# A change to a kernel

A Trainium2 kernel in Tile. Each change is traced through the code before it is run; then its result is given, and at the end why.

## The inputs

The reference program's inputs, by name, type and shape:

~~~text
x: float32 [4, 512, 512]
ctx_1024: float32 [4, 512, 256]
L0_attn_Wqkv_w: float32 [4096, 512]
L0_attn_Wqkv_b: float32 [4096]
L0_attn_lambda_q1: float32 [128]
L0_attn_lambda_k1: float32 [128]
L0_attn_lambda_q2: float32 [128]
L0_attn_lambda_k2: float32 [128]
L0_attn_subln_w: float32 [256]
L0_attn_out_w: float32 [512, 2048]
L0_attn_out_b: float32 [512]
L0_xattn_in_proj_w: float32 [512, 256]
L0_xattn_conv_w: float32 [512, 1, 4]
L0_xattn_conv_b: float32 [512]
L0_xattn_x_proj_w: float32 [48, 512]
L0_xattn_dt_proj_w: float32 [512, 16]
L0_xattn_dt_proj_b: float32 [512]
L0_xattn_A_log: float32 [512, 16]
L0_xattn_D: float32 [512]
L0_ffn_sw1: float32 [256, 512]
L0_ffn_swg: float32 [256, 512]
L0_ffn_sw2: float32 [512, 256]
L0_ffn_rw1: float32 [16, 256, 128]
L0_ffn_rwg: float32 [16, 256, 128]
L0_ffn_rw2: float32 [16, 128, 256]
L0_ffn_Wg: float32 [16, 512]
L0_ffn_Wdown: float32 [128, 512]
L0_ffn_Wup: float32 [512, 128]
L0_ffn_biases: float32 [16]
~~~

## The kernel

This version passes the check below. Lines that stand in the diff are not repeated here, as marked.

~~~python
import math
from contextlib import ExitStack
import concourse.bass as bass
import concourse.tile as tile
from concourse import mybir
from concourse.masks import make_causal_mask, make_identity
from concourse._compat import with_exitstack
F32 = mybir.dt.float32
AF = mybir.ActivationFunctionType
ALU = mybir.AluOpType
AX = mybir.AxisListType
PSUM = bass.MemoryType.PSUM
DRAM = bass.MemoryType.DRAM
P = 128
B, S, HID = 4, 512, 512
NT = S // P
NH, NG, HD = 8, 4, 128
LAMBDA_INIT = 0.8 - 0.6 * math.exp(-0.3 * 1)
EPS = 1e-5
CTX, DI, NST, DTR, KC = 256, 512, 16, 16, 4
# ... lines 21 to 34 stand in the diff
    tc: tile.TileContext,
    x, xT, ctxT,
    wqkvT, bqkv, bv, lam4, subln, owT, ob,
    inT, convw, convb, xpT, dtT, dtb, alog, dskip,
    sw1T, swgT, sw2T, rw1T, rwgT, rw2T, wgT, wdT, wuT, gbias,
    out,
):
    nc = tc.nc
# ... lines 43 to 50 stand in the diff
    make_identity(nc, ident)
    mhalf = const.tile([P, NT], F32, tag="mhalf", name="mhalf")
    nc.gpsimd.memset(mhalf, -0.5)
    one = const.tile([P, 1], F32, tag="one", name="one")
    nc.gpsimd.memset(one, 1.0)
# ... lines 56 to 343 stand in the diff
                nc.tensor.transpose(pt[:, i * P : (i + 1) * P], res[b][:, i, c * P : (c + 1) * P], ident)
            nc.scalar.copy(x2T[:, c, :], pt)
        pl = ps_m.tile([P, S], F32, tag="mm", name="ps_gate")
        for i in range(NT):
            for c in range(4):
                nc.tensor.matmul(
                    pl[:, i * NE : (i + 1) * NE], lhsT=x2T[:, c, i * P : (i + 1) * P], rhs=w_g[:, c, :],
                    start=(c == 0), stop=(c == 3),
                )
        pr = small.tile([P, NT, NE], F32, tag="pr", name="pr")
        nc.scalar.activation(pr.rearrange("p i e -> p (i e)"), pl[:, : NT * NE], AF.Sigmoid)
        sc = small.tile([P, NT, NE], F32, tag="sc", name="sc")
        nc.vector.tensor_tensor(sc, pr, gb.unsqueeze(1).to_broadcast([P, NT, NE]), ALU.add)
        m8 = small.tile([P, NT, 8], F32, tag="m8", name="m8")
        rp = small.tile([P, NT, NE], F32, tag="rp", name="rp")
        for i in range(NT):
            nc.vector.max(out=m8[:, i, :], in_=sc[:, i, :])
            nc.vector.match_replace(
                out=rp[:, i, :], in_to_replace=m8[:, i, :], in_values=sc[:, i, :], imm_value=-3e38
# ... lines 363 to 436 stand in the diff
        a = np.asarray(a).reshape(-1, P, *shape)
        return np.swapaxes(a, 0, 1)
    d = {
        "x": i["x"],
        "xT": np.swapaxes(i["x"], 1, 2),
        "ctxT": np.swapaxes(i["ctx_1024"], 1, 2),
        "wqkvT": i["L0_attn_Wqkv_w"].T,
        "bqkv": cols(i["L0_attn_Wqkv_b"]),
        "bv": i["L0_attn_Wqkv_b"][3072:],
        "lam4": np.concatenate([i[f"L0_attn_lambda_{n}"] for n in ("q1", "k1", "q2", "k2")]),
        "subln": cols(i["L0_attn_subln_w"]),
        "owT": i["L0_attn_out_w"].T,
        "ob": i["L0_attn_out_b"],
        "inT": i["L0_xattn_in_proj_w"].T,
        "convw": cols(i["L0_xattn_conv_w"], KC),
        "convb": cols(i["L0_xattn_conv_b"]),
        "xpT": i["L0_xattn_x_proj_w"].T,
        "dtT": i["L0_xattn_dt_proj_w"].T,
        "dtb": cols(i["L0_xattn_dt_proj_b"]),
        "alog": cols(i["L0_xattn_A_log"], NST),
        "dskip": cols(i["L0_xattn_D"]),
        "sw1T": i["L0_ffn_sw1"].T,
        "swgT": i["L0_ffn_swg"].T,
        "sw2T": i["L0_ffn_sw2"].T,
        "rw1T": i["L0_ffn_rw1"].transpose(2, 0, 1),
        "rwgT": i["L0_ffn_rwg"].transpose(2, 0, 1),
        "rw2T": i["L0_ffn_rw2"].reshape(NE, LAT, 2, P).transpose(3, 0, 2, 1),
        "wgT": i["L0_ffn_Wg"].T,
        "wdT": i["L0_ffn_Wdown"].T,
        "wuT": i["L0_ffn_Wup"].T,
        "gbias": i["L0_ffn_biases"],
    }
    return {k: np.ascontiguousarray(v) for k, v in d.items()}
def kernel(**inputs):
    import numpy as _np
    import concourse.bacc as _bacc
    from concourse.bass_utils import run_bass_kernel_spmd as _run
    nc = _bacc.Bacc("TRN2", target_bir_lowering=False, num_devices=1)
    arrays, args = {}, []
    for name, a in _layout({k: _np.asarray(v) for k, v in inputs.items()}).items():
        arrays[f"in_{name}_dram"] = a
        args.append(
            nc.dram_tensor(f"in_{name}_dram", a.shape, mybir.dt.from_np(a.dtype), kind="ExternalInput").ap()
        )
    args.append(nc.dram_tensor("out_0_dram", (B, S, HID), F32, kind="ExternalOutput").ap())
    with tile.TileContext(nc) as tc:
        decoder_kernel(tc, *args)
    r = _run(nc, [arrays], core_ids=[0])
    return r.results[0]["out_0_dram"]
~~~

## The check

Each version is built for the chip and then run in the instruction-level simulator with its race detector on. The run must end, and the outputs must be finite and agree with the reference within bounds. A version can fail by a data race, a semaphore race, a deadlock, NaN or inf, wrong values, a read of memory that it has not written, or a refusal by the build. The simulator fills memory that was never written with NaN and refuses most reads of bytes that still belong to an earlier tile. Tile gives a tile its slot at its first write; tiles of one tag take their slots in the order in which the code first writes them, while other ready work may be reordered; a deadlock over slots is found when the kernel is built. The race detector takes semaphore waits and drains, with what follows from them, as order. Queue order serves between TensorE's matmuls and transposes, except in the row-tile case below; on another engine it does not order a compute instruction's write after an earlier compute instruction's read, whatever the distance. It also counts as data races, when nothing orders them, two engines on one PSUM bank and 32-partition quadrant, reads included; two matmuls from different row tiles of one tiling mode into one bank and quadrant; and two Pool instructions in which different Q7 cores both read or both write the same 16 partitions, the cores being counted from each operand's start partition. A wait on an engine's compute instruction covers its earlier compute instructions. Most reads of SBUF or PSUM bytes last written under another tensor's name are refused, padding included.

## Change 1, to the kernel above

~~~diff
--- before.py
+++ after.py
@@ -21,14 +21,23 @@
 ND = DI // P
 LAT, FH, NE, SCALE = 128, 256, 16, 2.5
 NEG = -1e30
-def interleave(main, n_main, side, n_side):
-    done = 0
-    for k, _ in enumerate(main):
-        while done < n_side and done * n_main < (k + 1) * n_side:
+AHEAD = 1200
+PER_UNIT, PER_EXPERT = 54 / 160, 18 / 40
+def hurried(tc, steps, ahead):
+    while True:
+        with tc.high_priority(offset=ahead):
+            try:
+                next(steps)
+            except StopIteration:
+                return
+        yield
+def beside(main, side, per_main):
+    owed = 0.0
+    for _ in main:
+        owed += per_main
+        while owed >= 1:
             next(side, None)
-            done += 1
-    for _ in side:
-        pass
+            owed -= 1
 @with_exitstack
 def decoder_kernel(
     ctx: ExitStack,
@@ -43,8 +52,16 @@
     const = ctx.enter_context(tc.tile_pool(name="const", bufs=1))
     small = ctx.enter_context(tc.tile_pool(name="small", bufs=4))
     dram = ctx.enter_context(tc.tile_pool(name="scratch", bufs=1, space=DRAM))
-    def load(pool, shape, src, tag, bufs=None):
-        t = pool.tile(shape, F32, tag=tag, name=tag, bufs=bufs)
+    sp = ctx.enter_context(tc.tile_pool(name="scan", bufs=1))
+    wk_ = ctx.enter_context(tc.tile_pool(name="work", bufs=2))
+    wp = ctx.enter_context(tc.tile_pool(name="weights", bufs=1))
+    ps_s = ctx.enter_context(tc.tile_pool(name="ps_s", bufs=3, space=PSUM))
+    ps_t = ctx.enter_context(tc.tile_pool(name="ps_t", bufs=1, space=PSUM))
+    ps_o = ctx.enter_context(tc.tile_pool(name="ps_o", bufs=1, space=PSUM))
+    ps_m = ctx.enter_context(tc.tile_pool(name="ps_m", bufs=2, space=PSUM))
+    ps_x = ctx.enter_context(tc.tile_pool(name="ps_x", bufs=1, space=PSUM))
+    def load(pool, shape, src, tag, name=None, bufs=None):
+        t = pool.tile(shape, F32, tag=tag, name=name or tag, bufs=bufs)
         nc.sync.dma_start(out=t, in_=src)
         return t
     ident = const.tile([P, P], F32, tag="ident", name="ident")
@@ -56,288 +73,281 @@
     res = [const.tile([P, NT, HID], F32, tag=f"res{b}", name=f"res{b}") for b in range(B)]
     bc_d = [dram.tile([2, NST, S], F32, tag=f"bc{b}", name=f"bc_d{b}") for b in range(B)]
     y_d = [dram.tile([P, ND, S], F32, tag=f"y{b}", name=f"y_d{b}") for b in range(B)]
+    w_dr = [dram.tile([NE, S], F32, tag=f"w{b}", name=f"w_dr{b}") for b in range(B)]
+    das = [const.tile([P, 2, S], F32, tag=f"da{k}", name=f"da{k}") for k in range(3)]
+    for t in das:
+        nc.gpsimd.memset(t[:, 1, 0:1], 0.0)
     def layernorm(src, dst):
         st = small.tile([P, NT, 6], F32, tag="ln_st", name="ln_st")
         mv = small.tile([P, NT, 2], F32, tag="ln_mv", name="ln_mv")
         ve = small.tile([P, NT], F32, tag="ln_ve", name="ln_ve")
         rs = small.tile([P, NT], F32, tag="ln_rs", name="ln_rs")
+        nb = small.tile([P, NT], F32, tag="ln_nb", name="ln_nb")
         for i in range(NT):
             nc.vector.bn_stats(out=st[:, i, :], in_=src[:, i, :])
             nc.vector.bn_aggr(out=mv[:, i, :], in_=st[:, i, :])
         nc.vector.tensor_scalar(ve, mv[:, :, 1], EPS, None, ALU.add)
         nc.gpsimd.tensor_tensor(rs, ve, mhalf, ALU.pow)
-        for i in range(NT):
-            nc.vector.tensor_scalar(
-                dst[:, i, :], src[:, i, :], mv[:, i, 0:1], rs[:, i : i + 1], ALU.subtract, ALU.mult
+        nc.vector.scalar_tensor_tensor(nb, mv[:, :, 0], -1.0, rs, ALU.mult, ALU.mult)
+        for i in range(NT):
+            nc.scalar.activation(
+                dst[:, i, :], src[:, i, :], AF.Identity, bias=nb[:, i : i + 1], scale=rs[:, i : i + 1]
             )
-    with ExitStack() as st_a:
-        cA = st_a.enter_context(tc.tile_pool(name="cA", bufs=1))
-        wp = st_a.enter_context(tc.tile_pool(name="wA", bufs=1))
-        ap2 = st_a.enter_context(tc.tile_pool(name="attn", bufs=2))
-        mp = st_a.enter_context(tc.tile_pool(name="scan", bufs=1))
-        ps_s = st_a.enter_context(tc.tile_pool(name="ps_s", bufs=2, space=PSUM))
-        ps_t = st_a.enter_context(tc.tile_pool(name="ps_t", bufs=1, space=PSUM))
-        ps_o = st_a.enter_context(tc.tile_pool(name="ps_o", bufs=1, space=PSUM))
-        ps_m = st_a.enter_context(tc.tile_pool(name="ps_m", bufs=2, space=PSUM))
-        def load_group(g):
-            q = slice(g * 512, (g + 1) * 512)
-            k = slice(2048 + g * 256, 2048 + (g + 1) * 256)
-            v = slice(3072 + g * 256, 3072 + (g + 1) * 256)
-            wk = load(wp, [P, 4, 256], wqkvT[:, k].rearrange("(c p) n -> p c n", p=P), "wk")
-            wv = load(wp, [P, 4, 256], wqkvT[:, v].rearrange("(c p) n -> p c n", p=P), "wv")
-            wq = load(wp, [P, 4, 512], wqkvT[:, q].rearrange("(c p) n -> p c n", p=P), "wq")
-            ow = load(wp, [P, 4, HID], owT[g * 512 : (g + 1) * 512, :].rearrange("(c p) n -> p c n", p=P), "ow")
-            return wq, wk, wv, ow
-        def load_xT(b):
-            return load(ap2, [P, 4, S], xT[b].rearrange("(c p) t -> p c t", p=P), "xT")
-        bq = load(cA, [P, 32], bqkv, "bq")
-        w0 = load_group(0)
-        xT0 = load_xT(0)
-        w_in = load(cA, [P, 2, DI], inT.rearrange("(c p) n -> p c n", p=P), "w_in")
-        cw = load(cA, [P, ND, KC], convw, "cw")
-        cb = load(cA, [P, ND], convb, "cb")
-        w_xp = load(cA, [P, ND, 48], xpT.rearrange("(c p) n -> p c n", p=P), "w_xp")
-        w_dt = load(cA, [DTR, DI], dtT, "w_dt")
-        db = load(cA, [P, ND], dtb, "db")
-        dsk = load(cA, [P, ND], dskip, "dsk")
-        a_neg = load(cA, [P, ND, NST], alog, "a_neg")
-        nc.scalar.activation(a_neg, a_neg, AF.Exp)
-        nc.vector.tensor_scalar(a_neg, a_neg, -1.0, None, ALU.mult)
-        bvb = load(cA, [P, NG * 256], bv.partition_broadcast(P), "bvb")
-        obb = load(mp, [P, HID], ob.partition_broadcast(P), "row", bufs=4)
-        sub = load(cA, [P, 2], subln, "sub")
-        nc.vector.tensor_scalar(sub, sub, 1.0 - LAMBDA_INIT, None, ALU.mult)
-        lt = load(mp, [P, 4 * HD], lam4.partition_broadcast(P), "row", bufs=4)
-        lt = lt.rearrange("p (a c d) -> p a c d", a=2, c=2)
-        lp = mp.tile([P, 2, HD], F32, tag="row", name="lp", bufs=4)
-        ls = cA.tile([P, 2], F32, tag="ls", name="ls")
-        nlam = cA.tile([P, 1], F32, tag="nlam", name="nlam")
-        nc.vector.tensor_tensor(lp, lt[:, :, 0, :], lt[:, :, 1, :], ALU.mult)
-        nc.vector.tensor_reduce(ls, lp, AX.X, ALU.add)
-        nc.scalar.activation(ls, ls, AF.Exp)
-        nc.vector.tensor_tensor(nlam, ls[:, 1:2], ls[:, 0:1], ALU.subtract)
-        nc.vector.tensor_scalar(nlam, nlam, -LAMBDA_INIT, None, ALU.add)
-        mask = cA.tile([P, P], F32, tag="mask", name="mask")
-        make_causal_mask(nc, mask, NEG)
+    def load_qkv(g):
+        q = slice(g * 512, (g + 1) * 512)
+        k = slice(2048 + g * 256, 2048 + (g + 1) * 256)
+        v = slice(3072 + g * 256, 3072 + (g + 1) * 256)
+        wk = load(wp, [P, 4, 256], wqkvT[:, k].rearrange("(c p) n -> p c n", p=P), "wk")
+        wv = load(wp, [P, 4, 256], wqkvT[:, v].rearrange("(c p) n -> p c n", p=P), "wv")
+        wq = load(wp, [P, 4, 512], wqkvT[:, q].rearrange("(c p) n -> p c n", p=P), "wq")
+        return wq, wk, wv
+    def load_ow(g):
+        return load(wp, [P, 4, HID], owT[g * 512 : (g + 1) * 512, :].rearrange("(c p) n -> p c n", p=P), "ow")
+    def load_xT(b):
+        return load(wk_, [P, 4, S], xT[b].rearrange("(c p) t -> p c t", p=P), "t8", "xT", bufs=1)
+    xT0 = load_xT(0)
+    w0 = load_qkv(0)
+    bq = load(const, [P, 32], bqkv, "bq")
+    w_in = load(const, [P, 2, DI], inT.rearrange("(c p) n -> p c n", p=P), "w_in")
+    cw = load(const, [P, ND, KC], convw, "cw")
+    cb = load(const, [P, ND], convb, "cb")
+    cT0 = load(sp, [P, 2, S], ctxT[0].rearrange("(c p) t -> p c t", p=P), "pair", "cT", bufs=2)
+    bvb = load(const, [P, NG * 256], bv.partition_broadcast(P), "bvb")
+    w_xp = load(const, [P, ND, 48], xpT.rearrange("(c p) n -> p c n", p=P), "w_xp")
+    w_dt = load(const, [DTR, DI], dtT, "w_dt")
+    db = load(const, [P, ND], dtb, "db")
+    dsk = load(const, [P, ND], dskip, "dsk")
+    a_neg = load(const, [P, ND, NST], alog, "a_neg")
+    nc.scalar.activation(a_neg, a_neg, AF.Exp)
+    nc.vector.tensor_scalar(a_neg, a_neg, -1.0, None, ALU.mult)
+    sub = load(const, [P, 2], subln, "sub")
+    nc.vector.tensor_scalar(sub, sub, 1.0 - LAMBDA_INIT, None, ALU.mult)
+    lt = load(sp, [P, 4 * HD], lam4.partition_broadcast(P), "xm", "lt", bufs=2)
+    lt = lt.rearrange("p (a c d) -> p a c d", a=2, c=2)
+    lp = sp.tile([P, 2, HD], F32, tag="xm", name="lp", bufs=2)
+    ls = const.tile([P, 2], F32, tag="ls", name="ls")
+    nlam = const.tile([P, 1], F32, tag="nlam", name="nlam")
+    nc.vector.tensor_tensor(lp, lt[:, :, 0, :], lt[:, :, 1, :], ALU.mult)
+    nc.vector.tensor_reduce(ls, lp, AX.X, ALU.add)
+    nc.scalar.activation(ls, ls, AF.Exp)
+    nc.vector.tensor_tensor(nlam, ls[:, 1:2], ls[:, 0:1], ALU.subtract)
+    nc.vector.tensor_scalar(nlam, nlam, -LAMBDA_INIT, None, ALU.add)
+    mask = const.tile([P, S], F32, tag="mask", name="mask")
+    nc.gpsimd.memset(mask[:, : S - P], 0.0)
+    make_causal_mask(nc, mask[:, S - P :], NEG)
+    obb = load(wk_, [P, HID], ob.partition_broadcast(P), "pT", "obb")
+    for b in range(B):
+        nc.sync.dma_start(out=res[b], in_=x[b].rearrange("(i p) d -> p i d", p=P))
+        nc.gpsimd.tensor_tensor(res[b], res[b], obb.unsqueeze(1).to_broadcast([P, NT, HID]), ALU.add)
+    qk_scale = HD ** -0.5
+    def project_T(dst, w, n, xTb, col):
+        ps = ps_m.tile([P, S], F32, tag="mm", name="ps_qk")
+        for c in range(4):
+            nc.tensor.matmul(
+                ps, lhsT=w[:, c, n * P : (n + 1) * P], rhs=xTb[:, c, :], start=(c == 0), stop=(c == 3)
+            )
+        nc.scalar.activation(dst, ps, AF.Identity, bias=bq[:, col : col + 1])
+    def attention():
+        for g in range(NG):
+            wq, wk, wv = w0 if g == 0 else load_qkv(g)
+            ow = load_ow(g)
+            for b in range(B):
+                xTb = xT0 if g == 0 and b == 0 else load_xT(b)
+                kT = wk_.tile([P, 2, S], F32, tag="kT", name="kT")
+                for c in range(2):
+                    project_T(kT[:, c, :], wk, c, xTb, 16 + g * 2 + c)
+                v = wk_.tile([P, NT, 256], F32, tag="v", name="v")
+                for i in range(NT):
+                    ps = ps_m.tile([P, S], F32, tag="mm", name="ps_v")
+                    for c in range(4):
+                        nc.tensor.matmul(
+                            ps[:, :256], lhsT=xTb[:, c, i * P : (i + 1) * P], rhs=wv[:, c, :],
+                            start=(c == 0), stop=(c == 3),
+                        )
+                    nc.vector.tensor_tensor(
+                        v[:, i, :], ps[:, :256], bvb[:, g * 256 : (g + 1) * 256], ALU.add
+                    )
+                yield
+                qTs = []
+                for hh in range(2):
+                    qT = wk_.tile([P, 2, S], F32, tag="qT", name="qT")
+                    for c in range(2):
+                        project_T(qT[:, c, :], wq, hh * 2 + c, xTb, (g * 2 + hh) * 2 + c)
+                    qTs.append(qT)
+                oTs = []
+                for hh in range(2):
+                    qT = qTs[hh]
+                    o = wk_.tile([P, NT, 256], F32, tag="o", name="o")
+                    ms = small.tile([P, NT], F32, tag="ms", name="ms")
+                    for i in range(NT):
+                        w = (i + 1) * P
+                        nm = small.tile([P, 2], F32, tag="nm", name="nm")
+                        sm = small.tile([P, 2], F32, tag="sm", name="sm")
+                        e = wk_.tile([P, 2, S], F32, tag="e", name="e")
+                        for c in range(2):
+                            s = ps_s.tile([P, S], F32, tag="s", name="s")
+                            nc.tensor.matmul(
+                                s[:, :w], lhsT=qT[:, c, i * P : w], rhs=kT[:, c, :w], start=True, stop=True
+                            )
+                            nc.vector.tensor_tensor_reduce(
+                                out=e[:, c, :w], in0=s[:, :w], in1=mask[:, S - w :], scale=-qk_scale, scalar=3e38,
+                                op0=ALU.add, op1=ALU.min, accum_out=nm[:, c : c + 1],
+                            )
+                            nc.scalar.activation(
+                                e[:, c, :w], e[:, c, :w], AF.Exp, bias=nm[:, c : c + 1], scale=-1.0,
+                                accum_out=sm[:, c : c + 1],
+                            )
+                        rl = small.tile([P, 2], F32, tag="rl", name="rl")
+                        cf = small.tile([P, 1], F32, tag="cf", name="cf")
+                        nc.vector.reciprocal(rl, sm)
+                        nc.vector.scalar_tensor_tensor(
+                            cf, sm[:, 0:1], nlam, rl[:, 1:2], ALU.mult, ALU.mult
+                        )
+                        nc.vector.scalar_tensor_tensor(
+                            e[:, 0, :w], e[:, 1, :w], cf, e[:, 0, :w], ALU.mult, ALU.add
+                        )
+                        pt = ps_t.tile([P, S], F32, tag="tr", name="pt")
+                        for j in range(i + 1):
+                            nc.tensor.transpose(
+                                pt[:, j * P : (j + 1) * P], e[:, 0, j * P : (j + 1) * P], ident
+                            )
+                        pT = wk_.tile([P, S], F32, tag="pT", name="pT")
+                        nc.scalar.copy(pT[:, :w], pt[:, :w])
+                        po = ps_o.tile([P, 256], F32, tag="po", name="po")
+                        for j in range(i + 1):
+                            nc.tensor.matmul(
+                                po, lhsT=pT[:, j * P : (j + 1) * P], rhs=v[:, j, :],
+                                start=(j == 0), stop=(j == i),
+                            )
+                        nc.scalar.activation(o[:, i, :], po, AF.Copy, scale=rl[:, 0:1])
+                        sq = wk_.tile([P, 256], F32, tag="sq", name="sq", bufs=1)
+                        nc.scalar.activation(sq, o[:, i, :], AF.Square, accum_out=ms[:, i : i + 1])
+                        yield
+                    rs = small.tile([P, NT], F32, tag="rs", name="rs")
+                    nc.vector.tensor_scalar(ms, ms, 1.0 / 256, EPS, ALU.mult, ALU.add)
+                    nc.gpsimd.tensor_tensor(rs, ms, mhalf, ALU.pow)
+                    for i in range(NT):
+                        nc.scalar.activation(o[:, i, :], o[:, i, :], AF.Copy, scale=rs[:, i : i + 1])
+                    oT = wk_.tile([P, 2, S], F32, tag="oT", name="oT")
+                    for c in range(2):
+                        pt = ps_t.tile([P, S], F32, tag="tr", name="pt_o")
+                        for i in range(NT):
+                            nc.tensor.transpose(
+                                pt[:, i * P : (i + 1) * P], o[:, i, c * P : (c + 1) * P], ident
+                            )
+                        nc.scalar.activation(oT[:, c, :], pt, AF.Copy, scale=sub[:, c : c + 1])
+                    oTs.append(oT)
+                for i in range(NT):
+                    ps = ps_m.tile([P, HID], F32, tag="mm", name="ps_out")
+                    for c in range(4):
+                        nc.tensor.matmul(
+                            ps, lhsT=oTs[c // 2][:, c % 2, i * P : (i + 1) * P], rhs=ow[:, c, :],
+                            start=(c == 0), stop=(c == 3),
+                        )
+                    nc.vector.tensor_tensor(res[b][:, i, :], res[b][:, i, :], ps, ALU.add)
+                if g == NG - 1:
+                    layernorm(res[b], res[b])
+                yield
+    def scan():
+        turn = 0
         for b in range(B):
-            nc.sync.dma_start(out=res[b], in_=x[b].rearrange("(i p) d -> p i d", p=P))
-            nc.gpsimd.tensor_tensor(
-                res[b], res[b], obb.unsqueeze(1).to_broadcast([P, NT, HID]), ALU.add
+            cT = cT0 if b == 0 else load(
+                sp, [P, 2, S], ctxT[b].rearrange("(c p) t -> p c t", p=P), "pair", "cT", bufs=2
             )
-        qk_scale = HD ** -0.5
-        def project_T(dst, w, n, xTb, col):
-            ps = ps_m.tile([P, S], F32, tag="mm", name="ps_qk")
-            for c in range(4):
+            y = sp.tile([P, ND, S], F32, tag="y", name="y")
+            dt = sp.tile([P, ND, S], F32, tag="dt", name="dt")
+            du = sp.tile([P, ND, S], F32, tag="du", name="du")
+            for d in range(ND):
+                ps = ps_x.tile([P, S], F32, tag="x", name="ps_in")
+                for c in range(2):
+                    nc.tensor.matmul(
+                        ps, lhsT=w_in[:, c, d * P : (d + 1) * P], rhs=cT[:, c, :], start=(c == 0), stop=(c == 1)
+                    )
+                xm = sp.tile([P, S + KC - 1], F32, tag="xm", name="xm", bufs=2)
+                nc.gpsimd.memset(xm[:, : KC - 1], 0.0)
+                nc.scalar.copy(xm[:, KC - 1 :], ps)
+                cv = dt[:, d, :]
+                nc.vector.tensor_scalar(
+                    cv, xm[:, :S], cw[:, d, 0:1], cb[:, d : d + 1], ALU.mult, ALU.add
+                )
+                for k in range(1, KC):
+                    nc.vector.scalar_tensor_tensor(
+                        cv, xm[:, k : k + S], cw[:, d, k : k + 1], cv, ALU.mult, ALU.add
+                    )
+            yield
+            nc.scalar.activation(du, dt, AF.Sigmoid)
+            nc.gpsimd.tensor_tensor(y, dt, du, ALU.mult)
+            ps = ps_x.tile([P, S], F32, tag="x", name="ps_x")
+            for d in range(ND):
                 nc.tensor.matmul(
-                    ps, lhsT=w[:, c, n * P : (n + 1) * P], rhs=xTb[:, c, :], start=(c == 0), stop=(c == 3)
+                    ps[:48, :], lhsT=w_xp[:, d, :], rhs=y[:, d, :], start=(d == 0), stop=(d == ND - 1)
                 )
-            nc.scalar.activation(dst, ps, AF.Identity, bias=bq[:, col : col + 1])
-        def attention():
-            for g in range(NG):
-                wq, wk, wv, ow = w0 if g == 0 else load_group(g)
-                for b in range(B):
-                    xTb = xT0 if g == 0 and b == 0 else load_xT(b)
-                    kT = ap2.tile([P, 2, S], F32, tag="kT", name="kT")
-                    for c in range(2):
-                        project_T(kT[:, c, :], wk, c, xTb, 16 + g * 2 + c)
-                    v = ap2.tile([P, NT, 256], F32, tag="v", name="v")
-                    for i in range(NT):
-                        ps = ps_m.tile([P, S], F32, tag="mm", name="ps_v")
-                        for c in range(4):
-                            nc.tensor.matmul(
-                                ps[:, :256], lhsT=xTb[:, c, i * P : (i + 1) * P], rhs=wv[:, c, :],
-                                start=(c == 0), stop=(c == 3),
-                            )
-                        nc.vector.tensor_tensor(
-                            v[:, i, :], ps[:, :256], bvb[:, g * 256 : (g + 1) * 256], ALU.add
-                        )
-                    yield
-                    oTs = []
-                    for hh in range(2):
-                        qT = ap2.tile([P, 2, S], F32, tag="qT", name="qT")
-                        for c in range(2):
-                            project_T(qT[:, c, :], wq, hh * 2 + c, xTb, (g * 2 + hh) * 2 + c)
-                        o = ap2.tile([P, NT, 256], F32, tag="o", name="o")
-                        ms = small.tile([P, NT], F32, tag="ms", name="ms")
-                        for i in range(NT):
-                            w = (i + 1) * P
-                            s = ps_s.tile([P, 2, S], F32, tag="s", name="s")
-                            for c in range(2):
-                                nc.tensor.matmul(
-                                    s[:, c, :w], lhsT=qT[:, c, i * P : w], rhs=kT[:, c, :w], start=True, stop=True
-                                )
-                            nc.vector.tensor_tensor(
-                                s[:, :, i * P : w], s[:, :, i * P : w],
-                                mask.unsqueeze(1).to_broadcast([P, 2, P]), ALU.add,
-                            )
-                            nm = small.tile([P, 2], F32, tag="nm", name="nm")
-                            nc.vector.tensor_reduce(nm, s[:, :, :w], AX.X, ALU.max)
-                            nc.vector.tensor_scalar(nm, nm, -qk_scale, None, ALU.mult)
-                            e = ap2.tile([P, 2, S], F32, tag="e", name="e")
-                            sm = small.tile([P, 2], F32, tag="sm", name="sm")
-                            for c in range(2):
-                                nc.scalar.activation(
-                                    e[:, c, :w], s[:, c, :w], AF.Exp, bias=nm[:, c : c + 1], scale=qk_scale,
-                                    accum_out=sm[:, c : c + 1],
-                                )
-                            nc.vector.reciprocal(sm, sm)
-                            nc.vector.tensor_tensor(sm[:, 1:2], sm[:, 1:2], nlam, ALU.mult)
-                            nc.vector.tensor_scalar(e[:, 0, :w], e[:, 0, :w], sm[:, 0:1], None, ALU.mult)
-                            nc.vector.scalar_tensor_tensor(
-                                e[:, 0, :w], e[:, 1, :w], sm[:, 1:2], e[:, 0, :w], ALU.mult, ALU.add
-                            )
-                            pt = ps_t.tile([P, S], F32, tag="tr", name="pt")
-                            for j in range(i + 1):
-                                nc.tensor.transpose(
-                                    pt[:, j * P : (j + 1) * P], e[:, 0, j * P : (j + 1) * P], ident
-                                )
-                            pT = ap2.tile([P, S], F32, tag="pT", name="pT")
-                            nc.scalar.copy(pT[:, :w], pt[:, :w])
-                            po = ps_o.tile([P, 256], F32, tag="po", name="po")
-                            for j in range(i + 1):
-                                nc.tensor.matmul(
-                                    po, lhsT=pT[:, j * P : (j + 1) * P], rhs=v[:, j, :],
-                                    start=(j == 0), stop=(j == i),
-                                )
-                            nc.scalar.copy(o[:, i, :], po)
-                            sq = ap2.tile([P, 256], F32, tag="sq", name="sq")
-                            nc.scalar.activation(sq, o[:, i, :], AF.Square, accum_out=ms[:, i : i + 1])
-                            yield
-                        rs = small.tile([P, NT], F32, tag="rs", name="rs")
-                        nc.vector.tensor_scalar(ms, ms, 1.0 / 256, EPS, ALU.mult, ALU.add)
-                        nc.gpsimd.tensor_tensor(rs, ms, mhalf, ALU.pow)
-                        for i in range(NT):
-                            nc.vector.tensor_scalar(o[:, i, :], o[:, i, :], rs[:, i : i + 1], None, ALU.mult)
-                        oT = ap2.tile([P, 2, S], F32, tag="oT", name="oT", bufs=3)
-                        for c in range(2):
-                            pt = ps_t.tile([P, S], F32, tag="tr", name="pt_o")
-                            for i in range(NT):
-                                nc.tensor.transpose(
-                                    pt[:, i * P : (i + 1) * P], o[:, i, c * P : (c + 1) * P], ident
-                                )
-                            nc.scalar.activation(oT[:, c, :], pt, AF.Copy, scale=sub[:, c : c + 1])
-                        oTs.append(oT)
-                    for i in range(NT):
-                        ps = ps_m.tile([P, HID], F32, tag="mm", name="ps_out")
-                        for c in range(4):
-                            nc.tensor.matmul(
-                                ps, lhsT=oTs[c // 2][:, c % 2, i * P : (i + 1) * P], rhs=ow[:, c, :],
-                                start=(c == 0), stop=(c == 3),
-                            )
-                        nc.vector.tensor_tensor(res[b][:, i, :], res[b][:, i, :], ps, ALU.add)
-                    if g == NG - 1:
-                        layernorm(res[b], res[b])
-                    yield
-        def scan():
-            for b in range(B):
-                cT = load(mp, [P, 2, S], ctxT[b].rearrange("(c p) t -> p c t", p=P), "pair", bufs=2)
-                y = mp.tile([P, ND, S], F32, tag="y", name="y")
-                dt = mp.tile([P, ND, S], F32, tag="dt", name="dt")
-                du = mp.tile([P, ND, S], F32, tag="du", name="du")
-                for d in range(ND):
-                    ps = ps_m.tile([P, S], F32, tag="mm", name="ps_in")
-                    for c in range(2):
-                        nc.tensor.matmul(
-                            ps, lhsT=w_in[:, c, d * P : (d + 1) * P], rhs=cT[:, c, :], start=(c == 0), stop=(c == 1)
-                        )
-                    xm = mp.tile([P, S + KC - 1], F32, tag="xm", name="xm", bufs=2)
-                    nc.gpsimd.memset(xm[:, : KC - 1], 0.0)
-                    nc.scalar.copy(xm[:, KC - 1 :], ps)
-                    cv = dt[:, d, :]
-                    nc.vector.tensor_scalar(
-                        cv, xm[:, :S], cw[:, d, 0:1], cb[:, d : d + 1], ALU.mult, ALU.add
-                    )
-                    for k in range(1, KC):
-                        nc.vector.scalar_tensor_tensor(
-                            cv, xm[:, k : k + S], cw[:, d, k : k + 1], cv, ALU.mult, ALU.add
-                        )
+            xd = sp.tile([48, S], F32, tag="xd", name="xd")
+            nc.scalar.copy(xd, ps[:48, :])
+            nc.sync.dma_start(out=bc_d[b].rearrange("t n l -> (t n) l"), in_=xd[DTR:48, :])
+            yield
+            low = []
+            for d in range(ND):
+                ps = ps_x.tile([P, S], F32, tag="x", name="ps_dt")
+                nc.tensor.matmul(
+                    ps, lhsT=w_dt[:, d * P : (d + 1) * P], rhs=xd[:DTR, :], start=True, stop=True
+                )
+                t = du[:, d, :]
+                nc.scalar.activation(t, ps, AF.Abs, bias=db[:, d : d + 1])
+                nc.vector.tensor_scalar(dt[:, d, :], ps, db[:, d : d + 1], 0.0, ALU.add, ALU.max)
+                nc.scalar.activation(t, t, AF.Exp, scale=-1.0)
+                if d % 2 == 0:
+                    low.append(sp.tile([P, 2, S], F32, tag="h", name="lo", bufs=3))
+                lo = low[-1][:, d % 2, :]
+                nc.vector.tensor_scalar(lo, t, 1.0, -1.0, ALU.add, ALU.add)
+                nc.vector.tensor_tensor(lo, t, lo, ALU.subtract)
+            nc.scalar.activation(du, du, AF.Ln, bias=one)
+            for d in range(ND):
+                nc.gpsimd.tensor_tensor(du[:, d, :], du[:, d, :], low[d // 2][:, d % 2, :], ALU.add)
+                nc.gpsimd.tensor_tensor(dt[:, d, :], dt[:, d, :], du[:, d, :], ALU.add)
+                nc.gpsimd.tensor_tensor(du[:, d, :], dt[:, d, :], y[:, d, :], ALU.mult)
+                nc.vector.tensor_scalar(y[:, d, :], y[:, d, :], dsk[:, d : d + 1], None, ALU.mult)
+            for n in range(NST):
+                bc = sp.tile([P, 2, S], F32, tag="pair", name="bc", bufs=2)
+                nc.sync.dma_start(out=bc, in_=bc_d[b][:, n, :].partition_broadcast(P))
+                for d in range(0, ND, 2):
+                    h = sp.tile([P, 2, S], F32, tag="h", name="h", bufs=3)
+                    nc.vector.tensor_tensor(
+                        h, du[:, d : d + 2, :], bc[:, 0:1, :].to_broadcast([P, 2, S]), ALU.mult
+                    )
+                    da = das[turn % 3]
+                    turn += 1
+                    nc.scalar.activation(da[:, 0, :], dt[:, d, :], AF.Exp, scale=a_neg[:, d, n : n + 1])
+                    nc.scalar.activation(
+                        da[:, 1, 1:], dt[:, d + 1, 1:], AF.Exp, scale=a_neg[:, d + 1, n : n + 1]
+                    )
+                    hf = h.rearrange("p a t -> p (a t)")
+                    nc.vector.tensor_tensor_scan(
+                        hf, da.rearrange("p a t -> p (a t)"), hf, 0.0, ALU.mult, ALU.add
+                    )
+                    nc.vector.tensor_tensor(h, h, bc[:, 1:2, :].to_broadcast([P, 2, S]), ALU.mult)
+                    nc.vector.tensor_tensor(y[:, d : d + 2, :], y[:, d : d + 2, :], h, ALU.add)
                 yield
-                nc.scalar.activation(du, dt, AF.Sigmoid)
-                nc.gpsimd.tensor_tensor(y, dt, du, ALU.mult)
-                ps = ps_m.tile([P, S], F32, tag="mm", name="ps_x")
-                for d in range(ND):
-                    nc.tensor.matmul(
-                        ps[:48, :], lhsT=w_xp[:, d, :], rhs=y[:, d, :], start=(d == 0), stop=(d == ND - 1)
-                    )
-                xd = mp.tile([48, S], F32, tag="xd", name="xd")
-                nc.scalar.copy(xd, ps[:48, :])
-                nc.sync.dma_start(out=bc_d[b].rearrange("t n l -> (t n) l"), in_=xd[DTR:48, :])
-                yield
-                low = []
-                for d in range(ND):
-                    ps = ps_m.tile([P, S], F32, tag="mm", name="ps_dt")
-                    nc.tensor.matmul(
-                        ps, lhsT=w_dt[:, d * P : (d + 1) * P], rhs=xd[:DTR, :], start=True, stop=True
-                    )
-                    t = du[:, d, :]
-                    nc.scalar.activation(t, ps, AF.Abs, bias=db[:, d : d + 1])
-                    nc.vector.tensor_scalar(dt[:, d, :], ps, db[:, d : d + 1], 0.0, ALU.add, ALU.max)
-                    nc.scalar.activation(t, t, AF.Exp, scale=-1.0)
-                    lo = mp.tile([P, S], F32, tag="row", name="lo", bufs=4)
-                    nc.vector.tensor_scalar(lo, t, 1.0, -1.0, ALU.add, ALU.add)
-                    nc.vector.tensor_tensor(lo, t, lo, ALU.subtract)
-                    low.append(lo)
-                nc.scalar.activation(du, du, AF.Ln, bias=one)
-                for d in range(ND):
-                    nc.gpsimd.tensor_tensor(du[:, d, :], du[:, d, :], low[d], ALU.add)
-                    nc.gpsimd.tensor_tensor(dt[:, d, :], dt[:, d, :], du[:, d, :], ALU.add)
-                    nc.gpsimd.tensor_tensor(du[:, d, :], dt[:, d, :], y[:, d, :], ALU.mult)
-                    nc.vector.tensor_scalar(y[:, d, :], y[:, d, :], dsk[:, d : d + 1], None, ALU.mult)
-                for n in range(NST):
-                    bc = mp.tile([P, 2, S], F32, tag="pair", name="bc", bufs=2)
-                    nc.sync.dma_start(
-                        out=bc,
-                        in_=bc_d[b][:, n, :].partition_broadcast(P),
-                    )
-                    for d in range(0, ND, 2):
-                        h = mp.tile([P, 2, S], F32, tag="h", name="h", bufs=3)
-                        nc.vector.tensor_tensor(
-                            h, du[:, d : d + 2, :], bc[:, 0:1, :].to_broadcast([P, 2, S]), ALU.mult
-                        )
-                        for k in range(2):
-                            da = mp.tile([P, S], F32, tag="row", name="da", bufs=4)
-                            nc.scalar.activation(
-                                da, dt[:, d + k, :], AF.Exp, scale=a_neg[:, d + k, n : n + 1]
-                            )
-                            nc.vector.tensor_tensor_scan(h[:, k, :], da, h[:, k, :], 0.0, ALU.mult, ALU.add)
-                        nc.vector.tensor_tensor(h, h, bc[:, 1:2, :].to_broadcast([P, 2, S]), ALU.mult)
-                        nc.vector.tensor_tensor(y[:, d : d + 2, :], y[:, d : d + 2, :], h, ALU.add)
-                    yield
-                nc.sync.dma_start(out=y_d[b], in_=y)
-        interleave(attention(), NG * B * 10, scan(), B * (2 + NST))
-    fw = ctx.enter_context(tc.tile_pool(name="fw", bufs=1))
-    fp = ctx.enter_context(tc.tile_pool(name="ffn", bufs=2))
-    ps_t = ctx.enter_context(tc.tile_pool(name="ps_ft", bufs=2, space=PSUM))
-    ps_m = ctx.enter_context(tc.tile_pool(name="ps_fm", bufs=2, space=PSUM))
-    ps_g = ctx.enter_context(tc.tile_pool(name="ps_fg", bufs=3, space=PSUM))
-    ps_a = ctx.enter_context(tc.tile_pool(name="ps_fa", bufs=1, space=PSUM))
-    w_g = load(fw, [P, 4, NE], wgT.rearrange("(c p) n -> p c n", p=P), "w_g")
-    gb = load(fw, [P, NE], gbias.partition_broadcast(P), "gb")
-    w_d = load(fw, [P, 4, LAT], wdT.rearrange("(c p) n -> p c n", p=P), "w_d")
-    w_sg = load(fw, [P, 4, FH], swgT.rearrange("(c p) n -> p c n", p=P), "w_sg")
-    w_s1 = load(fw, [P, 4, FH], sw1T.rearrange("(c p) n -> p c n", p=P), "w_s1")
-    w_s2 = load(fw, [P, 2, HID], sw2T.rearrange("(c p) n -> p c n", p=P), "w_s2")
-    sel = fw.tile([NE, NE, P], F32, tag="sel", name="sel")
-    nc.vector.tensor_copy(sel, ident[:NE, :NE].unsqueeze(2).to_broadcast([NE, NE, P]))
+            nc.sync.dma_start(out=y_d[b], in_=y)
     def glu(pg, ph, dst):
-        r = fp.tile([P, S], F32, tag="relu", name="relu", bufs=3)
+        r = wk_.tile([P, S], F32, tag="e", name="relu")
         nc.scalar.activation(r, pg, AF.Relu)
-        nc.vector.scalar_tensor_tensor(r, pg, 0.0, r, ALU.max, ALU.mult)
+        nc.scalar.activation(r, r, AF.Square)
         nc.vector.tensor_tensor(dst, r, ph, ALU.mult)
     def prologue(b):
-        yb = fp.tile([P, ND, S], F32, tag="yb", name="yb")
-        nc.sync.dma_start(out=yb, in_=y_d[b])
-        sg = fp.tile([P, NT, HID], F32, tag="sg", name="sgx")
-        nc.scalar.activation(sg, res[b], AF.Sigmoid)
-        nc.gpsimd.tensor_tensor(sg, sg, res[b], ALU.mult)
-        nc.vector.tensor_tensor(yb, yb, sg, ALU.mult)
+        yb = load(wk_, [P, ND, S], y_d[b], "t8", "yb", bufs=1)
+        for i in range(NT):
+            sg = wk_.tile([P, HID], F32, tag="pT", name="sg")
+            nc.scalar.activation(sg, res[b][:, i, :], AF.Sigmoid)
+            nc.gpsimd.tensor_tensor(sg, sg, res[b][:, i, :], ALU.mult)
+            nc.vector.tensor_tensor(yb[:, i, :], yb[:, i, :], sg, ALU.mult)
         for i in range(NT):
             pt = ps_t.tile([P, HID], F32, tag="tr", name="pt_y")
             for d in range(ND):
                 nc.tensor.transpose(pt[:, d * P : (d + 1) * P], yb[:, d, i * P : (i + 1) * P], ident)
             nc.vector.tensor_tensor(res[b][:, i, :], res[b][:, i, :], pt, ALU.add)
         layernorm(res[b], res[b])
-        x2T = fp.tile([P, 4, S], F32, tag="x2T", name="x2T")
+        x2T = wk_.tile([P, 4, S], F32, tag="t8", name="x2T", bufs=1)
         for c in range(4):
             pt = ps_t.tile([P, S], F32, tag="tr", name="pt_x")
             for i in range(NT):
@@ -363,74 +373,89 @@
             )
         nc.vector.tensor_tensor(rp, rp, sc, ALU.not_equal)
         nc.vector.tensor_tensor(pr, pr, rp, ALU.mult)
-        sp = small.tile([P, NT], F32, tag="sp", name="sp")
-        nc.vector.tensor_reduce(sp, pr, AX.X, ALU.add)
-        nc.vector.reciprocal(sp, sp)
+        sp_ = small.tile([P, NT], F32, tag="sp", name="sp")
+        nc.vector.tensor_reduce(sp_, pr, AX.X, ALU.add)
+        nc.vector.reciprocal(sp_, sp_)
         nc.vector.scalar_tensor_tensor(
-            pr, pr, SCALE, sp.unsqueeze(2).to_broadcast([P, NT, NE]), ALU.mult, ALU.mult
+            pr, pr, SCALE, sp_.unsqueeze(2).to_broadcast([P, NT, NE]), ALU.mult, ALU.mult
         )
         pt = ps_t.tile([P, S], F32, tag="tr", name="pt_w")
         for i in range(NT):
             nc.tensor.transpose(pt[:NE, i * P : (i + 1) * P], pr[:, i, :], ident)
-        wT = fp.tile([NE, S], F32, tag="wT", name="wT")
-        nc.vector.tensor_copy(wT, pt[:NE, :])
+        wT = wk_.tile([NE, S], F32, tag="sq", name="wT", bufs=1)
+        nc.scalar.copy(wT, pt[:NE, :])
+        nc.sync.dma_start(out=w_dr[b], in_=wT)
         ps = ps_m.tile([P, S], F32, tag="mm", name="ps_lat")
         for c in range(4):
             nc.tensor.matmul(ps, lhsT=w_d[:, c, :], rhs=x2T[:, c, :], start=(c == 0), stop=(c == 3))
-        xl = fp.tile([P, S], F32, tag="xl", name="xl")
+        xl = wk_.tile([P, S], F32, tag="kT", name="xl")
         nc.scalar.copy(xl, ps)
-        sh = fp.tile([P, 2, S], F32, tag="sh", name="sh")
+        sh = wk_.tile([P, 2, S], F32, tag="v", name="sh")
         for k in range(2):
-            pg = ps_g.tile([P, S], F32, tag="gh", name="pg_s")
+            pg = ps_s.tile([P, S], F32, tag="s", name="pg_s")
             for c in range(4):
                 nc.tensor.matmul(
                     pg, lhsT=w_sg[:, c, k * P : (k + 1) * P], rhs=x2T[:, c, :], start=(c == 0), stop=(c == 3)
                 )
-            ph = ps_g.tile([P, S], F32, tag="gh", name="ph_s")
+            ph = ps_s.tile([P, S], F32, tag="s", name="ph_s")
             for c in range(4):
                 nc.tensor.matmul(
                     ph, lhsT=w_s1[:, c, k * P : (k + 1) * P], rhs=x2T[:, c, :], start=(c == 0), stop=(c == 3)
                 )
             glu(pg, ph, sh[:, k, :])
-        return wT, xl, sh
-    ahead = prologue(0)
-    w_u = load(fw, [P, HID], wuT, "w_u")
-    w_rg = load(fw, [P, NE, FH], rwgT, "w_rg")
-    w_r1 = load(fw, [P, NE, FH], rw1T, "w_r1")
-    w_r2 = load(fw, [P, NE, 2, LAT], rw2T, "w_r2")
-    for b in range(B):
-        wT, xl, sh = ahead
-        pa = ps_a.tile([P, S], F32, tag="pa", name="pa")
-        for e in range(NE):
-            if e == NE // 4 and b + 1 < B:
-                ahead = prologue(b + 1)
-            pw = ps_m.tile([P, S], F32, tag="mm", name="ps_w")
-            nc.tensor.matmul(pw, lhsT=sel[:, e, :], rhs=wT, start=True, stop=True)
-            xw = fp.tile([P, S], F32, tag="xw", name="xw", bufs=3)
-            nc.vector.tensor_tensor(xw, xl, pw, ALU.mult)
-            for k in range(2):
-                pg = ps_g.tile([P, S], F32, tag="gh", name="pg")
-                nc.tensor.matmul(pg, lhsT=w_rg[:, e, k * P : (k + 1) * P], rhs=xl, start=True, stop=True)
-                ph = ps_g.tile([P, S], F32, tag="gh", name="ph")
-                nc.tensor.matmul(ph, lhsT=w_r1[:, e, k * P : (k + 1) * P], rhs=xw, start=True, stop=True)
-                ht = fp.tile([P, S], F32, tag="ht", name="ht", bufs=3)
-                glu(pg, ph, ht)
-                nc.tensor.matmul(
-                    pa, lhsT=w_r2[:, e, k, :], rhs=ht,
-                    start=(e == 0 and k == 0), stop=(e == NE - 1 and k == 1),
-                )
-        aT = fp.tile([P, S], F32, tag="aT", name="aT")
-        nc.scalar.copy(aT, pa)
-        for i in range(NT):
-            po = ps_m.tile([P, HID], F32, tag="mm", name="ps_y")
-            for k in range(2):
-                nc.tensor.matmul(
-                    po, lhsT=sh[:, k, i * P : (i + 1) * P], rhs=w_s2[:, k, :], start=(k == 0), stop=False
-                )
-            nc.tensor.matmul(po, lhsT=aT[:, i * P : (i + 1) * P], rhs=w_u, start=False, stop=True)
-            nc.vector.tensor_tensor(res[b][:, i, :], res[b][:, i, :], po, ALU.add)
-        layernorm(res[b], res[b])
-        nc.sync.dma_start(out=out[b].rearrange("(i p) d -> p i d", p=P), in_=res[b])
+        return xl, sh
+    sc_steps = scan()
+    beside(hurried(tc, attention(), AHEAD), sc_steps, PER_UNIT)
+    w_g = load(wp, [P, 4, NE], wgT.rearrange("(c p) n -> p c n", p=P), "w_g")
+    gb = load(wp, [P, NE], gbias.partition_broadcast(P), "gb")
+    w_d = load(wp, [P, 4, LAT], wdT.rearrange("(c p) n -> p c n", p=P), "w_d")
+    w_sg = load(wp, [P, 4, FH], swgT.rearrange("(c p) n -> p c n", p=P), "wk", "w_sg")
+    w_s1 = load(wp, [P, 4, FH], sw1T.rearrange("(c p) n -> p c n", p=P), "wv", "w_s1")
+    w_s2 = load(wp, [P, 2, HID], sw2T.rearrange("(c p) n -> p c n", p=P), "wq", "w_s2")
+    w_u = load(wp, [P, HID], wuT, "ow", "w_u")
+    def feed():
+        ahead = prologue(0)
+        yield
+        for b in range(B):
+            xl, sh = ahead
+            pa = ps_o.tile([P, S], F32, tag="po", name="pa")
+            for e in range(NE):
+                if e == NE // 4 and b + 1 < B:
+                    ahead = prologue(b + 1)
+                w_e = wp.tile([P, 3, FH], F32, tag="w_e", name="w_e", bufs=2)
+                nc.sync.dma_start(out=w_e[:, 0, :], in_=rwgT[:, e, :])
+                nc.sync.dma_start(out=w_e[:, 1, :], in_=rw1T[:, e, :])
+                nc.sync.dma_start(out=w_e[:, 2, :].rearrange("p (k n) -> p k n", k=2), in_=rw2T[:, e, :, :])
+                wb = wk_.tile([P, S], F32, tag="qT", name="wb")
+                nc.sync.dma_start(out=wb, in_=w_dr[b][e, :].partition_broadcast(P))
+                xw = wk_.tile([P, S], F32, tag="oT", name="xw")
+                nc.gpsimd.tensor_tensor(xw, xl, wb, ALU.mult)
+                for k in range(2):
+                    pg = ps_s.tile([P, S], F32, tag="s", name="pg")
+                    nc.tensor.matmul(pg, lhsT=w_e[:, 0, k * P : (k + 1) * P], rhs=xl, start=True, stop=True)
+                    ph = ps_s.tile([P, S], F32, tag="s", name="ph")
+                    nc.tensor.matmul(ph, lhsT=w_e[:, 1, k * P : (k + 1) * P], rhs=xw, start=True, stop=True)
+                    ht = wk_.tile([P, S], F32, tag="o", name="ht")
+                    glu(pg, ph, ht)
+                    nc.tensor.matmul(
+                        pa, lhsT=w_e[:, 2, k * LAT : (k + 1) * LAT], rhs=ht,
+                        start=(e == 0 and k == 0), stop=(e == NE - 1 and k == 1),
+                    )
+                yield
+            aT = wk_.tile([P, S], F32, tag="pT", name="aT")
+            nc.scalar.copy(aT, pa)
+            for i in range(NT):
+                po = ps_m.tile([P, HID], F32, tag="mm", name="ps_y")
+                for k in range(2):
+                    nc.tensor.matmul(
+                        po, lhsT=sh[:, k, i * P : (i + 1) * P], rhs=w_s2[:, k, :], start=(k == 0), stop=False
+                    )
+                nc.tensor.matmul(po, lhsT=aT[:, i * P : (i + 1) * P], rhs=w_u, start=False, stop=True)
+                nc.vector.tensor_tensor(res[b][:, i, :], res[b][:, i, :], po, ALU.add)
+            layernorm(res[b], res[b])
+            nc.sync.dma_start(out=out[b].rearrange("(i p) d -> p i d", p=P), in_=res[b])
+            yield
+    beside(hurried(tc, feed(), AHEAD), sc_steps, PER_EXPERT)
 def _layout(i):
     import numpy as np
     def cols(a, *shape):
~~~

### Trace

**Step 1, hunks in order.**
- Hunk 1: `interleave`, which ended with `for _ in side: pass`, is replaced by `hurried` and `beside`. `PER_UNIT` is 54/160 and `PER_EXPERT` is 18/40.
- Hunk 2: pools `scan`, `work`, `weights` and five PSUM pools (3+1+1+2+1) now live for the whole kernel. `load` gains a name.
- Hunk 3, setup: adds DRAM `w_dr`, three fixed `das` tiles and a bias tile in `layernorm`; the mask widens to [P, 512].
- Hunk 3, attention: per-bank scores, `tensor_tensor_reduce`, and normalisation delayed to `rl`.
- Hunk 3, scan: one scan over a pair, with `das[turn % 3]`.
- Hunk 3, prologue: tags `t8`, `pT`, `e` are reused.
- Hunk 4: `wT` goes to DRAM `w_dr`. Expert weights stream through `w_e`. `feed()` is a generator run beside the rest of `scan()`.

**Step 2, PSUM.** Each tile occupies one bank: `s` 3, `tr` 1, `po` 1, `mm` 2, `x` 1, which makes 8. The tag `po` holds [P, 256] and later `pa` [P, 512] fp32 = 2048 bytes, exactly one bank. It fits.

**Step 3, SBUF in bytes (small tiles rounded to 32).**
- const: ident 512, mhalf and one 64, res 32768, das 12288, bq 128, w_in 4096, cw and cb 96, bvb 4096, w_xp 768, w_dt 2048, db and dsk 64, a_neg 256, sub, ls and nlam 96, mask 2048. Sum 59328.
- scan: pair 8192, y/dt/du 24576, xm 2×2080, xd 2048, h 12288. Sum 51264.
- work: t8, kT, v, qT, o, e, oT at 8192 each, pT 4096, sq 2048. Sum 63488.
- weights: 4096+4096+8192+8192+256+64+2048+6144 = 33088.
- small: about 1344 × 4 = 5376.

The total is 212544. The SBUF page of the Trainium skill gives about 208 KiB usable, 212992. A few hundred bytes remain, so it appears to fit, narrowly.

**Step 4, attention numbers.** Does the masked maximum survive? `e` is (s + mask)·(−qk_scale), and `op1=ALU.min` accumulates −max into `nm`. Exp with scale −1 and bias `nm` gives exp(scaled s − max). At i=0, w=128 and `mask[:, 384:]` is the triangle. At i=3, w=512 and the whole mask is used, its first 384 columns being zero from `memset`. `cf` is sm0·nlam/sm1, and the later `scale=rl[:, 0:1]` turns e0 + cf·e1 into e0/sm0 + nlam·e1/sm1, as before. The algebra agrees.

**Step 5, paired scan.** Does state leak from row d to row d+1? `da[:, 1, 1:]` is rewritten each turn, and column 0 of the second half keeps the 0.0 set by `nc.gpsimd.memset(t[:, 1, 0:1], 0.0)`. At flat index 512 the recurrence is 0·state + h, a restart. Every byte of `da` is written before the scan reads it. The three fixed tiles rotate with tracked dependencies.

**Step 6, slots.** `h` has three slots. `low` takes two tiles, both read before the n loop needs their slots again. `t8` has one: in `prologue`, `yb` is last read by the transposes before `x2T` is written, and `x2T` is finished before the next `yb`. `kT` and `v` hold `xl` and `sh` of b and b+1, two slots each. `qT` holds both heads in two slots. `oT` likewise holds two, read by `ps_out` before the next batch. `pa` is released by `aT` before the next `pa`. Program order never needs an extra slot.

**Step 7, operands.** `nc.gpsimd.tensor_tensor(xw, xl, wb, ALU.mult)` takes only SBUF operands, as GpSimd must. `glu` reads one PSUM tensor per vector instruction. `w_dr[b]` is written by `prologue(b)`, which precedes the experts of b that read it.

**Step 8, does `y_d[b]` get written before `prologue(b)` reads it?** The unconditional drain of the side generator is gone, so the calls have to be counted. For each b, `scan()` yields once after the convolution, once after the `bc_d` DMA and once for each of 16 n: 18. The line `nc.sync.dma_start(out=y_d[b], in_=y)` stands after the n loop, so it runs on the call after the 18th yield of that b:
- y_d[0] at call 19
- y_d[1] at call 37
- y_d[2] at call 55
- y_d[3] at call 73

Attention yields 1 + 8 + 1 = 10 times per (g, b), 160 in all. `hurried` yields once per unit. 160 · 0.3375 = 54, or 53 if rounding loses the last. The first `beside` therefore makes at most 54 calls.

**Step 9, the feed phase.** The second `beside` starts with `owed = 0.0` and adds 0.45 per unit. Units are one for `prologue(0)`, then 17 per batch (16 experts and the tail). `prologue(b + 1)` is called inside the unit e = 4.
- prologue(0): no feed calls, 54 made, 19 needed. Closed.
- prologue(1): 1+4 = 5 units done, 2.25, so 2 calls. 56 made, 37 needed. Closed.
- prologue(2): 1+17+4 = 22 units, 9.9, so 9 calls. 63 made, 55 needed. Closed.
- prologue(3): 1+34+4 = 39 units, 17.55, so 17 calls. 71 made, 73 needed. Not closed.

After call 71 the scan of b=3 has ended n=14. Call 72 does n=15, and call 73 emits the write of `y_d[3]` at about unit 43. Inside unit 40, `yb = load(wk_, [P, ND, S], y_d[b], "t8", "yb", bufs=1)` with b=3 is already emitted.

**Step 10, can anything repair this order?** Tile tracks dependencies as instructions are traced. A read traced before the only write of `y_d[3]` has no writer to wait for; the later write could at most be held behind the read. `high_priority` changes scheduling, not that relation. `y_d[3]` has its own tag `y3`, and no other line writes it. The read therefore meets a DRAM tile that has no first write, and hence no slot or only NaN fill. Rounding can only lower the 71. A later drain (69 units give 31 calls) comes after the read.

**Step 11, weighing.** Space is tight but adds up, and the slots and arithmetic hold. The certain fault, on every schedule, is that `prologue(3)` reads `y_d[3]` two scan calls too early. The expected form is a read of never-written memory. NaN reaching `out[3]` is the alternative label if that read is let through.

Verdict before the run: it reads memory that it has not written, or goes out of bounds (chance of passing: 4 in 100).

### Result

The version produced NaN or inf.

~~~text
NonfiniteError: y_d3_107 has 262144 nan elements, 100%
~~~

## Trying a fix

Steps 8 to 10 found it: `y_d3_107` is `y_d[3]`, whose 128 × 4 × 512 = 262144 elements are all unwritten when `prologue(3)` loads them. The repair must supply two more `scan()` calls by then, so the rate `PER_EXPERT` is raised.

~~~diff
--- before.py
+++ after.py
@@ -23,5 +23,5 @@
 NEG = -1e30
 AHEAD = 1200
-PER_UNIT, PER_EXPERT = 54 / 160, 18 / 40
+PER_UNIT, PER_EXPERT = 54 / 160, 22 / 40
 def hurried(tc, steps, ahead):
     while True:
~~~

Before `prologue(3)`, 39 units at 0.55 give 21.45, so 21 calls; with 53 or 54 from attention that is at least 74, above the 73 needed. Earlier prologues only gain calls. Pools, slots and instruction operands are unchanged; only the trace order of the last scan steps moves, and their tags belong to the scan alone. The remaining risk is a second fault in the final batches, or values outside the bounds, that the NaN hid. Chance of passing: 88 in 100.

The patched version passed the check.

The run confirms the raised rate, though not on a chip. It cures the fault: the write is now traced before the load, so the load has a tracked write to wait for. But a count still carries that order; a drain before `prologue(b + 1)` would tie them. "their tags belong to the scan alone" is false: `lt` and `lp` share `xm`. "Earlier prologues only gain calls" is loose: none loses any, but only `prologue(2)` gains, 12 calls for 9, while `prologue(0)` keeps 0 and `prologue(1)` keeps 2.

## Why change 1 failed

A tracked dependency can only point to an access traced earlier. A read traced before the only write of its tensor has nothing to wait for, and no priority changes that. The result comes from the code's order and the NaN fill stated in the check.

Before the change, `for _ in side: pass` finished the scan ahead of the feed-forward part.

On a chip. The harm would be real (not run): the DMA would load whatever HBM held, and batch 3's output would be wrong.

The trace in hindsight. The real cause was reached, and steps 8 and 9 decided it; their call counts hold.

Step 11 is off in one place: "The expected form is a read of never-written memory". The result was NaN, a label which the step held only as the alternative, and the `NonfiniteError` names `y_d3_107` itself, not `out[3]`. Step 10 left the same point open with "no slot or only NaN fill"; the result settles it as NaN fill.

The patched version, which differs only in the rate, also shows that the allocation which step 3 found narrow does build. The run named no second fault.

To carry over. When a full drain of a side generator is replaced by a rate, count the side calls made before each consumer is traced, and compare them with the call that emits its producer. Here that call comes one after the batch's last yield.
